# A change to a kernel

A Trainium2 kernel in raw Bass for eight cores. Each change is traced through the code before it is run; then its result is given, and at the end why.

## The inputs

From the reference program:

~~~python
kernel_name = 'mk_decoder_preln_d2_seqx_r4_1bd807'
~~~

The reference program's inputs, by name, type and shape, before any split over the cores:

~~~text
x: float32 [8, 256, 256]
ctx_1024: float32 [8, 77, 256]
mask_1x1xSxS2_fk1: float32 [1, 1, 256, 77]
L0_attn_w_qkv: float32 [768, 256]
L0_attn_b_qkv: float32 [768]
L0_attn_qn_w: float32 [16]
L0_attn_kn_w: float32 [16]
L0_attn_w_proj: float32 [256, 256]
L0_attn_b_proj: float32 [256]
L0_xattn_Wq: float32 [256, 256]
L0_xattn_Wk: float32 [256, 256]
L0_xattn_Wv: float32 [256, 256]
L0_xattn_gq: float32 [16]
L0_xattn_bq: float32 [16]
L0_xattn_gk: float32 [16]
L0_xattn_bk: float32 [16]
L0_xattn_Wo: float32 [256, 256]
L0_xattn_bo: float32 [256]
L0_ffn_centroids: float32 [16, 256]
L0_ffn_expert_biases: float32 [16]
L0_ffn_Wr: float32 [16, 256, 256]
L0_ffn_br: float32 [16, 256]
L0_ffn_Ws: float32 [2, 256, 256]
L0_ffn_bs: float32 [2, 256]
L1_attn_Wq: float32 [256, 256]
L1_attn_bq: float32 [256]
L1_attn_Wk: float32 [256, 256]
L1_attn_bk: float32 [256]
L1_attn_Wv: float32 [256, 256]
L1_attn_bv: float32 [256]
L1_attn_Wo: float32 [256, 256]
L1_attn_bo: float32 [256]
L1_attn_head_mask: float32 [16]
L1_xattn_wq_w: float32 [256, 256]
L1_xattn_wq_b: float32 [256]
L1_xattn_wk_w: float32 [256, 256]
L1_xattn_wk_b: float32 [256]
L1_xattn_wv_w: float32 [256, 256]
L1_xattn_wv_b: float32 [256]
L1_xattn_dense_w: float32 [256, 256]
L1_xattn_dense_b: float32 [256]
L1_ffn_sim_matrix: float32 [256, 8]
L1_ffn_gates: float32 [8]
L1_ffn_q_proj: float32 [8, 256, 128]
L1_ffn_k_proj: float32 [8, 256, 128]
L1_ffn_v_proj: float32 [8, 256, 128]
L1_ffn_o_proj: float32 [8, 128, 256]
~~~

## The kernel

This version passes the check below. Parts that the changes do not touch are left out, as marked.

~~~python
import numpy as np
from contextlib import ExitStack
import concourse.bass as bass
from concourse import mybir
fp32 = mybir.dt.float32
fp32r = mybir.dt.float32r
bf16 = mybir.dt.bfloat16
ALU = mybir.AluOpType
ACT = mybir.ActivationFunctionType
AX = mybir.AxisListType
CORES = 8
S, C = 256, 256
SK = 77
H, DH = 16, 16
P = 128
T = S // P
CT = C // P
HG = 4
G = H // HG
# ... lines 20 to 22 left out
N_ROUTED, N_ATTN = 16, 8
TILES_OF = (slice(0, 1), slice(1, 3))
# ... lines 25 to 30 left out
WARM = dict(a0_row=10, a0_norm=7, a0_between=2, a0_weights=5, a0_maxima=14, a0_columns=2, a0_rows=4, a0_group=4, x0_norm=14, x0_split=16, x0_scores=8,
            f0_norm=12, f0_end=26, a1_group=4, x1_norm=16, x1_project=3, x1_split=4, x1_shift=16, x1_group=2, f1_norm=10)
def wait_apart(engine):
    engine.nop(nofuse=True)
class Layer:
    def __init__(self, sync, gpsimd, tensor, scalar, vector):
        self.sync, self.gpsimd, self.tensor, self.scalar, self.vector = sync, gpsimd, tensor, scalar, vector
def tile(t):
    return slice(t * P, (t + 1) * P)
# ... lines 40 to 52 stand in the diff
        dve.wait_ge(shared.moments_done, n)
    def centre(self, dve, t):
        nc, shared = self.nc, self.shared
        if self.scaled:
            self.wait_scaled(dve, t)
            nc.vector.tensor_scalar(shared.xc[:, t], shared.x[:, t, :], shared.mean_var[:, t, 0:1], shared.rstd[:, t:t + 1],
# ... lines 59 to 64 stand in the diff
            n = self.tiles + t + 1
            pool.wait_ge(shared.moments_done, n)
            nc.gpsimd.tensor_scalar(shared.var_eps[:, t:t + 1], shared.mean_var[:, t, 1:2], LN_EPS, None, ALU.add).then_inc(shared.var_eps_done, 1)
            pool.wait_ge(shared.var_eps_done, n)
            nc.gpsimd.tensor_tensor(shared.rstd[:, t:t + 1], shared.var_eps[:, t:t + 1], shared.neg_half[:, 0:1], ALU.pow).then_inc(shared.rstd_done, 1)
            pool.wait_ge(shared.rstd_done, n)
    def scale_quickly(self, act, t):
        nc, shared, n = self.nc, self.shared, self.tiles + t + 1
        act.wait_ge(shared.moments_done, n)
        nc.scalar.activation(shared.var_eps[:, t:t + 1], shared.mean_var[:, t, 1:2], ACT.Ln, bias=shared.ln_eps[:, :]).then_inc(shared.var_eps_done, 1)
        act.wait_ge(shared.var_eps_done, n)
        nc.scalar.activation(shared.rstd[:, t:t + 1], shared.var_eps[:, t:t + 1], ACT.Exp, scale=-0.5).then_inc(shared.rstd_done, 1)
    def transpose(self, pe, bank, t):
        pe.wait_ge(self.shared.xc_done, self.tiles + t + 1)
        for c in range(CT):
            last = self.nc.tensor.transpose(bank[:, c, :], self.shared.xc[:, t, tile(c)], self.shared.ident[:, :])
        last.then_inc(self.shared.xc_t_in_psum, 1)
    def transposed(self, act, bank, t):
        act.wait_ge(self.shared.xc_t_in_psum, self.tiles + t + 1)
        self.nc.scalar.activation(self.shared.xc_t[:, :, tile(t)], bank, ACT.Copy).then_inc(self.shared.xc_t_done, 1)
    def wait_transposed(self, engine, t):
        engine.wait_ge(self.shared.xc_t_done, self.tiles + t + 1)
    def wait_scaled(self, engine, t):
        engine.wait_ge(self.shared.rstd_done, self.tiles + t + 1)
# ... lines 89 to 102 left out
def self_attention(nc, shared, name, norm, following, wqkv, wo, wait_weights, wait_late, wait_values, columns=None, values_bias=None, biases=None,
                   gains=None, wait_row=None, keys=None, opening=None, start_others=None, wait_copied=None):
    x = shared.x
    normed = gains is not None
    with ExitStack() as ctx:
        def sb(n, shape, dt=fp32):
            return ctx.enter_context(nc.sbuf_tensor(f"{name}_{n}", shape, dt))
        def ps(n, shape, dt=fp32):
            return ctx.enter_context(nc.psum_tensor(f"{name}_{n}", shape, dt))
        def signal(n):
            shared.signals.append(nc.alloc_semaphore(f"{name}_{n}"))
            return shared.signals[-1]
# ... lines 115 to 132 left out
        place = {n: ps(f"{'score' if n[0] == 's' else 'max'}_bank{n[1]}", [P, T, S]) for n in ("s0", "s1", "s2", "m0", "m1", "m2")}
        rows_bank = ps("rows_bank", [P, T, S])
        weighed_bank = ps("weighed_bank", [P, T, S])
        max_place = [place[n] for n in PLACE_OF_MAXIMA]
        score_place = [place[n] for n in PLACE_OF_SCORES]
        xn_bank = [place[f"s{t}"][:, 0, :].rearrange("p (c s) -> p c s", c=CT) for t in range(T)]
        qk_bank = [place[f"m{t}"] for t in range(T)]
        k_t_bank = [(place["m0"] if normed else weighed_bank)[:, 0, :], place["s2"][:, 0, :]]
        q_t_bank = [place["m2"][:, 0, :], rows_bank[:, 0, :]]
        v_bank = weighed_bank
        ctx_bank = place["s0"][:, :, :].rearrange("p t s -> p (t s)")
# ... lines 144 to 150 stand in the diff
        k_t_in_psum = signal("k_t_in_psum")
        q_t_in_psum = signal("q_t_in_psum")
        q_t_done = signal("q_t_done")
        k_t_done = [signal(f"k_t_done{m}") for m in range(CT)]
# ... lines 155 to 167 left out
        attn_in_psum = signal("attn_in_psum")
        den_done = signal("den_done")
        log_done = signal("log_done")
        recip_done = signal("recip_done")
# ... lines 172 to 177 stand in the diff
            ln_ms_done = signal("ln_ms_done")
            head_rs_done = signal("head_rs_done")
            key_gain_done = signal("key_gain_done")
            qk_scaled = signal("qk_scaled")
# ... lines 182 to 186 left out
        def gpsimd(pool):
            if opening:
                opening.gpsimd(pool)
                norm.scale(pool)
# ... lines 191 to 196 left out
            if normed:
                wait_late(pool)
                nc.gpsimd.tensor_tensor(key_gain[:, :], gains[:, 0:2], gains[:, 2:3].broadcast_to([P, 2]), ALU.mult).then_inc(key_gain_done, 1)
# ... lines 200 to 202 left out
            if not normed:
                wait_values(pool)
                pool.wait_ge(v_copied, 1)
                nc.gpsimd.tensor_tensor(v[:, :, :, 0:DH], v[:, :, :, 0:DH],
                                        values_bias.rearrange("p (h d) -> p h d", d=DH).unsqueeze(1).broadcast_to([P, T, H, DH]), ALU.add).then_inc(v_done, 1)
                pool.wait_ge(v_done, 1)
        def tensor(pe):
            def project_tokens(t):
                norm.wait_transposed(pe, t)
# ... lines 212 to 215 left out
            def transpose_qk(t):
                pe.wait_ge(qk_scaled, t + 1)
                for m in range(CT):
                    for which, bank, in_psum in ((1, k_t_bank[m], k_t_in_psum), (0, q_t_bank[m], q_t_in_psum)):
                        nc.tensor.transpose(bank[:, tile(t)], qk[:, t, which, tile(m)], shared.ident[:, :]).then_inc(in_psum, 1)
            def project_features(m, which):
                bank, in_psum = ((q_t_bank[m], q_t_in_psum), (k_t_bank[m], k_t_in_psum))[which]
# ... lines 223 to 233 left out
            def wait_max_place(n):
# ... lines 235 to 238 left out
                elif n <= 1:
                    norm.wait_transposed(pe, T - 1)
# ... lines 241 to 308 left out
                    for j in range(HG):
                        last = nc.tensor.matmul(attn_bank[g][32 * j:32 * j + 32, :], v[:, kt, head_of(g, j), :], probs[:, g * HG + j, kt, :],
                                                start=(kt == 0), stop=(kt == T - 1))
                last.then_inc(attn_in_psum, 1)
# ... lines 313 to 318 stand in the diff
                for t in range(T):
                    last = nc.tensor.matmul(out_bank[t], attn[:, g, tile(t)], wo[:, g, :], start=(g == 0), stop=(g == G - 1))
                    if g == G - 1:
                        last.then_inc(out_in_psum, 1)
# ... lines 323 to 325 left out
            norm.transpose(pe, xn_bank[0], 0)
            shared.keep_warm(weighed_bank[:, 0, :], f"{name}_between")
            norm.transpose(pe, xn_bank[1], 1)
            if normed:
# ... lines 330 to 337 left out
                shared.keep_warm(place["s1"][:, 0, :], f"{name}_split")
# ... lines 339 to 342 left out
                shared.keep_warm(place["s1"][:, 0, :], f"{name}_second")
# ... lines 344 to 348 left out
            else:
                wait_weights(pe)
                norm.wait_transposed(pe, T - 1)
# ... lines 352 to 385 left out
        def scalar(act):
# ... lines 387 to 395 left out
            def copy_q(m):
# ... lines 397 to 399 left out
                else:
                    act.wait_ge(q_t_in_psum, m + 1)
                    nc.scalar.activation(q_t[:, m, :], q_t_bank[m], ACT.Identity, bias=columns[:, m, 0:1]).then_inc(q_t_done, 1)
# ... lines 403 to 471 left out
        def vector(dve):
            def projected(t):
                dve.wait_ge(qk_in_psum, t + 1)
                norm.wait_scaled(dve, t)
                nc.vector.scalar_tensor_tensor(qk[:, t], qk_bank[t][:, :, :], rstd[:, t:t + 1], biases[:, 0:2 * C].rearrange("p (a c) -> p a c", a=2),
                                               ALU.mult, ALU.add).then_inc(qk_done, 1)
# ... lines 478 to 486 left out
            def values(t):
                dve.wait_ge(v_in_psum, T)
                dve.wait_ge(v_ones_done, 1)
                nc.vector.scalar_tensor_tensor(v[:, t, :, 0:DH], v_bank[:, t, :].rearrange("p (h d) -> p h d", d=DH), rstd[:, t:t + 1],
                                               biases[:, 2 * C:3 * C].rearrange("p (h d) -> p h d", d=DH), ALU.mult, ALU.add).then_inc(v_done, 1)
            def copy_keys(e):
                if normed:
                    dve.wait_ge(k_t_in_psum, CT * (T - 1) + 1)
                    dve.wait_ge(key_gain_done, 1)
                    nc.vector.tensor_scalar(k_t[e][:, 0, :], k_t_bank[0], key_gain[:, e:e + 1], None, ALU.mult).then_inc(k_t_done[0], 1)
                else:
                    dve.wait_ge(k_t_in_psum, 1)
                    nc.vector.tensor_scalar(k_t[e][:, 0, :], k_t_bank[0], shared.parity[:, e:e + 1], columns[:, 0, 1 + e:2 + e],
                                            ALU.mult, ALU.add).then_inc(k_t_done[0], 1)
            def maximum(n):
                dve.wait_ge(max_in_psum[n % HG], n // HG + 1)
                nc.vector.tensor_reduce(neg_max[:, :, n], max_place[n][:, :, :], AX.X, ALU.max, negate=True).then_inc(max_done, 1)
            def max_parts(g):
# ... lines 505 to 510 left out
                nc.vector.tensor_tensor(low, neg_max[:, :, heads(g)], high, ALU.subtract).then_inc(max_columns_done, 1)
# ... lines 512 to 515 left out
            def divide(g):
                dve.wait_ge(recip_done, g + 1)
                nc.vector.tensor_tensor(attn[:, g], attn_bank[g], den[:, g], ALU.mult).then_inc(attn_done, 1)
# ... lines 519 to 545 left out
            max_parts(2)
            maximum(14)
            maximum(15)
            denominator(0)
# ... lines 550 to 555 stand in the diff
            denominator(2)
            divide(2)
            denominator(3)
# ... lines 559 to 575 stand in the diff
        self.nc, self.shared, self.wkv, self.wq, self.gain, self.offset = nc, shared, wkv, wq, gain, offset
        self.k_t, self.v = shared.ctx_k_t, shared.ctx_v
        self.in_psum, self.copied, self.worked, self.normed, self.k_t_in_psum, self.k_t_done = (
            nc.alloc_semaphore(f"{name}_{n}") for n in
            ("kv_in_psum", "kv_copied", "kv_worked", "k_normed", "k_t_in_psum", "ctx_k_t_done"))
    def project(self, pe, bank):
        self.wait(pe)
        for c in range(CT):
            last = self.nc.tensor.matmul(bank[0:SK, :], self.shared.ctx_t[:, c, :], self.wkv[:, c, :], start=(c == 0), stop=(c == CT - 1))
        last.then_inc(self.in_psum, 1)
    def copy(self, act, bank):
        act.wait_ge(self.in_psum, 1)
        self.nc.scalar.activation(self.shared.ctx_kv[0:SK, :], bank[0:SK, :], ACT.Copy).then_inc(self.copied, 1)
    def prepare(self, pool):
        ops, shared = self.nc.gpsimd, self.shared
# ... lines 591 to 600 left out
        sums = shared.ctx_sums[0:SK, :]
# ... lines 602 to 621 left out
        ops.tensor_tensor(k, k, per_head(sums), ALU.mult).then_inc(self.normed, 1)
        pool.wait_ge(self.normed, 1)
        self.wait_wq(pool)
        wq = self.wq[:, :, :].rearrange("p c (h d) -> p (c h) d", d=DH)
# ... lines 626 to 643 left out
class ContextKeys:
    def __init__(self, nc, shared, name, wkv, wait, columns, values_bias):
        self.nc, self.shared, self.wkv, self.wait, self.columns, self.values_bias = nc, shared, wkv, wait, columns, values_bias
        self.k_t, self.v = shared.next_ctx_k_t, shared.next_ctx_v
        self.ones_done, self.in_psum, self.copied = (nc.alloc_semaphore(f"{name}_{n}") for n in ("ctx_ones_done", "kv_in_psum", "kv_copied"))
# ... lines 649 to 651 left out
    def project(self, pe, bank):
# ... lines 653 to 659 left out
        self.nc.tensor.matmul(bank[0:SK, C:2 * C], self.shared.ones[0:1, 0:SK], self.values_bias, start=False, stop=True).then_inc(self.in_psum, 1)
    def copy(self, dve, bank):
        dve.wait_ge(self.in_psum, 1)
        for m in range(CT):
            for e in range(2):
                self.nc.vector.tensor_scalar(self.k_t[:, e, m, :], bank[:, m * SK:(m + 1) * SK], self.shared.parity[:, e:e + 1],
                                             self.columns[:, m, 1 + e:2 + e], ALU.mult, ALU.add).then_inc(self.copied, 1)
        dve.wait_ge(self.ones_done, 1)
        self.nc.vector.tensor_copy(self.v[:, :, 0:DH], bank[0:SK, C:2 * C].rearrange("p (h d) -> p h d", d=DH)).then_inc(self.copied, 1)
    def wait_keys(self, pe):
        pe.wait_ge(self.copied, 2 * CT + 1)
def cross_attention(nc, shared, name, norm, following, keys, wq, wo, wait_late, columns, mask=None, at_start=None, at_end=None, w_split=None, router=None,
# ... lines 672 to 675 left out
    with ExitStack() as ctx:
        def sb(n, shape, dt=fp32):
            return ctx.enter_context(nc.sbuf_tensor(f"{name}_{n}", shape, dt))
        def ps(n, shape, dt=fp32):
            return ctx.enter_context(nc.psum_tensor(f"{name}_{n}", shape, dt))
        def signal(n):
            shared.signals.append(nc.alloc_semaphore(f"{name}_{n}"))
            return shared.signals[-1]
        xn_t, rstd = norm.xc_t, norm.rstd
# ... lines 685 to 703 left out
        pair_bank = [ps(f"pair_bank{n}", [P, 2, 2 * S]) for n in range(2)]
        score_bank = [pair_bank[0], pair_bank[1], tile_banks, q_banks] if masked else [pair_bank[0], tile_banks, pair_bank[1], pair_bank[0]]
        xn_bank = [b[:, 0:S].rearrange("p (c s) -> p c s", c=CT) for b in tile_bank]
        q_t_bank = [b[:, 0:S] for b in (q_bank if masked else tile_bank)]
# ... lines 708 to 714 stand in the diff
        q_in_psum = signal("q_in_psum")
        q_t_done = [signal(f"q_t_done{m}") for m in range(CT)]
        scores_in_psum = [signal(f"scores_in_psum{g}") for g in range(G)]
        probs_done = signal("probs_done")
        attn_in_psum = signal("attn_in_psum")
# ... lines 720 to 725 stand in the diff
            shifted_done = signal("shifted_done")
            last_shifted = signal("last_shifted")
            shifted_t_in_psum = signal("shifted_t_in_psum")
            den_done = signal("den_done")
# ... lines 730 to 738 left out
        def shift(engine, g):
            flat = "p t h s -> p (t h) s"
            return engine.tensor_tensor(shifted[:, g].rearrange(flat), masked_scores[:, g].rearrange(flat),
                                        neg_max[:, g].rearrange("p t h -> p (t h)").unsqueeze(2).broadcast_to([P, T * HG, SK]), ALU.add)
        def sync(sp):
            pass
        def gpsimd(pool):
# ... lines 746 to 751 left out
            else:
                norm.scale(pool)
            if at_end:
                at_end(pool)
        def tensor(pe):
            def project_tokens(t):
                norm.wait_transposed(pe, t)
                for c in range(CT):
                    last = nc.tensor.matmul(q_bank[t][:, 0:C], xn_t[:, c, tile(t)], wq[:, c, :], start=(c == 0), stop=(c == CT - 1))
                last.then_inc(q_in_psum, 1)
            def project_features(m):
                norm.wait_transposed(pe, T - 1)
                if m == 1:
                    pe.wait_ge(router.floor_done, 1)
                for c in range(CT):
                    last = nc.tensor.matmul(q_t_bank[m], wq[:, c, tile(m)], xn_t[:, c, :], start=(c == 0), stop=(c == CT - 1))
                last.then_inc(q_in_psum, 1)
            def transpose_q(t):
                pe.wait_ge(q_done, t + 1)
                if t == 0:
                    norm.wait_transposed(pe, T - 1)
# ... lines 773 to 826 left out
            def output_tile(g, t):
                pe.wait_ge(attn_done, g + 1)
                last = nc.tensor.matmul(out_bank[t], attn[:, g, tile(t)], wo[:, g, :], start=(g == 0), stop=(g == G - 1))
                if g == G - 1:
                    last.then_inc(out_in_psum, 1)
# ... lines 832 to 837 stand in the diff
            if masked:
                router.norms(pe)
            shared.keep_warm(pair_bank[0][:, 0, 0:S], f"{name}_norm")
            for t in range(T):
                norm.transpose(pe, xn_bank[t], t)
            wait_weights(pe)
            if masked:
                shared.keep_warm(pair_bank[0][:, 0, 0:S], f"{name}_project")
                for m in range(CT):
                    project_features(m)
                shared.keep_warm(pair_bank[0][:, 0, 0:S], f"{name}_split")
                softmax_scores()
                pe.wait_ge(masked_done, T)
                shared.keep_warm(pair_bank[0][:, 0, 0:S], f"{name}_shift")
# ... lines 852 to 883 left out
        def scalar(act):
            def square(t):
                act.wait_ge(q_in_psum, t + 1)
                norm.wait_scaled(act, t)
# ... lines 888 to 893 left out
            def copy_q(m):
                act.wait_ge(q_in_psum, m + 1)
                nc.scalar.activation(q_t[:, m, :], q_t_bank[m], ACT.Identity, bias=columns[:, m, 0:1]).then_inc(q_t_done[m], 1)
# ... lines 897 to 937 left out
        def vector(dve):
            def sum_squares(t):
                dve.wait_ge(sq_done, t + 1)
                nc.vector.tensor_reduce(head_ss[:, t, :], q_sq[:, t].rearrange("p (h d) -> p h d", d=DH), AX.X, ALU.add).then_inc(ss_done, 1)
            def scale_heads(t):
                dve.wait_ge(head_rs_done, t + 1)
                nc.vector.scalar_tensor_tensor(q[:, t].rearrange("p (h d) -> p h d", d=DH), q_bank[t][:, 0:C].rearrange("p (h d) -> p h d", d=DH),
                                               rstd[:, t:t + 1], head_rs[:, t, :].unsqueeze(2).broadcast_to([P, H, DH]), ALU.mult, ALU.mult)\
                    .then_inc(q_done, 1)
            def copy_q(m):
                if masked:
                    dve.wait_ge(q_in_psum, m + 1)
                    nc.vector.tensor_scalar(q_t[:, m, :], q_t_bank[m], columns[:, m, 0:1], None, ALU.add).then_inc(q_t_done[m], 1)
                else:
                    dve.wait_ge(q_t_in_psum, CT * (T - 1) + m + 1)
                    nc.vector.tensor_scalar(q_t[:, m, :], q_t_bank[m], columns[:, 0:1], columns[:, 1:2], ALU.mult, ALU.add).then_inc(q_t_done[m], 1)
            def mask_scores(g, t):
                dve.wait_ge(scores_in_psum[g], t + 1)
                nc.vector.scalar_tensor_tensor(masked_scores[:, g, t], token_scores[g][:, t], SCALE,
                                               mask[:, t, :].unsqueeze(1).broadcast_to([P, HG, SK]), ALU.mult, ALU.add).then_inc(masked_done, 1)
            def maxima(g):
                dve.wait_ge(masked_done, T * (g + 1))
                nc.vector.tensor_reduce(neg_max[:, g], masked_scores[:, g], AX.X, ALU.max, negate=True).then_inc(max_done, 1)
# ... lines 961 to 964 left out
            def divide(g):
                dve.wait_ge(recip_done, (1, 2, 2, 3)[g])
                nc.vector.tensor_tensor(attn[:, g], attn_bank[g], den[:, g], ALU.mult).then_inc(attn_done, 1)
            def copy_attn(g):
                dve.wait_ge(attn_in_psum, g + 1)
# ... lines 970 to 975 stand in the diff
                        mask_scores(g, t)
                    maxima(g)
                dve.wait_ge(max_done, G)
                shift(nc.vector, G - 1).then_inc(last_shifted, 1)
# ... lines 980 to 987 left out
            else:
                for t in range(T):
                    sum_squares(t)
                for t in range(T):
                    scale_heads(t)
# ... lines 993 to 998 stand in the diff
        return Layer(sync, gpsimd, tensor, scalar, vector)
BANKS = 4
EARLY_PAIRS = 2
ADDED_AT = 10
class ExpertWeights:
    def __init__(self, nc, weights, high, low, wait):
        self.nc, self.weights, self.high, self.low, self.wait = nc, weights, high, low, wait
        self.high_done = nc.alloc_semaphore("f0_w_high_done")
        self.low_done = nc.alloc_semaphore("f0_w_low_done")
    def round_high(self, act, pair):
        self.nc.scalar.activation(self.high[pair], self.weights[pair], ACT.Copy).then_inc(self.high_done, 1)
    def take_low(self, pool, pair):
        pool.wait_ge(self.high_done, pair + 1)
        self.nc.gpsimd.tensor_tensor(self.low[pair], self.weights[pair], self.high[pair].bitcast(fp32), ALU.subtract).then_inc(self.low_done, 1)
        pool.wait_ge(self.low_done, pair + 1)
def shared_and_routed_experts(nc, shared, name, norm, following, wait_weights, wait_shared, w_split, centroids, bias, ws, wb, at_end):
# ... lines 1015 to 1017 left out
    with ExitStack() as ctx:
        def sb(n, shape, dt=fp32):
            return ctx.enter_context(nc.sbuf_tensor(f"{name}_{n}", shape, dt))
        def ps(n, shape, dt=fp32):
            return ctx.enter_context(nc.psum_tensor(f"{name}_{n}", shape, dt))
        def signal(n):
            shared.signals.append(nc.alloc_semaphore(f"{name}_{n}"))
            return shared.signals[-1]
        xc, u_t, rstd = norm.xc, norm.xc_t, norm.rstd
# ... lines 1027 to 1075 left out
        def gpsimd(pool):
            constants = 0
            def constant(place, value):
                nonlocal constants
                constants += 1
                nc.gpsimd.memset(place, value).then_inc(constants_done, 1)
# ... lines 1082 to 1091 left out
        def tensor(pe):
            def route():
                norm.wait_transposed(pe, T - 1)
# ... lines 1095 to 1110 left out
            def biases():
# ... lines 1112 to 1162 left out
        def vector(dve):
# ... lines 1164 to 1167 left out
            def route():
                dve.wait_ge(logits_in_psum, 1)
                for t in range(T):
                    norm.wait_scaled(dve, t)
# ... lines 1172 to 1174 left out
                nc.vector.tensor_reduce(neg_top[:, :], logits[:, :, :], AX.X, ALU.max, negate=True).then_inc(neg_top_done, 1)
            def gate():
# ... lines 1177 to 1180 left out
                for t in range(T):
                    nc.vector.tensor_scalar(softmax[:, t, 0:N_ROUTED], exps[:, t, :], recip[:, t:t + 1], None, ALU.mult).then_inc(softmax_done, 1)
# ... lines 1183 to 1196 left out
                for t in range(T):
                    nc.vector.tensor_scalar(scaled_gates[:, t, :], gates[:, t, 0:N_ROUTED], rstd[:, t:t + 1], None, ALU.mult).then_inc(scaled_gates_done, 1)
            def add_u(t):
                nc.vector.scalar_tensor_tensor(acc[:, t, :], xc[:, t, :], rstd[:, t:t + 1], x[:, t, :], ALU.mult, ALU.add).then_inc(shared_added, 1)
# ... lines 1201 to 1205 left out
            def add_biases(t):
                dve.wait_ge(biases_in_psum, 1)
                dve.wait_ge(shared_added, T + t + 1)
                nc.vector.tensor_tensor(acc[:, t, :], bias_bank[:, t, :], acc[:, t, :], ALU.add).then_inc(shared_added, 1)
            def add_experts(n):
                e, t = 2 * (n // T), n % T
                dve.wait_ge(expert_in_psum, n + 1)
                for k in range(2):
# ... lines 1214 to 1223 left out
                    nc.vector.scalar_tensor_tensor(dst, expert_bank[n % BANKS][:, k * C:(k + 1) * C], scaled_gates[:, t, e + k:e + k + 1],
                                                   acc[:, t, :], ALU.mult, ALU.add).then_inc((first_added, pair_added)[k], 1)
# ... lines 1226 to 1244 left out
RING = 4
class Router:
    def __init__(self, nc, shared, sim, gate, wait, wait_ones):
        self.nc, self.shared, self.sim, self.gate, self.wait, self.wait_ones = nc, shared, sim, gate, wait, wait_ones
        self.sq_done, self.in_psum, self.floor_done, self.norm_done, self.sim_done, self.gate_done = (
            nc.alloc_semaphore(f"router_{n}") for n in ("sq_done", "in_psum", "floor_done", "norm_done", "sim_done", "gate_done"))
# ... lines 1251 to 1254 left out
    def norms(self, pe):
# ... lines 1256 to 1260 left out
    def floor(self, dve):
        dve.wait_ge(self.in_psum, 1)
        self.nc.vector.tensor_scalar(self.shared.sim_norm[:, :], self.bank, NORM_EPS ** 2, None, ALU.max).then_inc(self.floor_done, 1)
        dve.wait_ge(self.gate_done, 1)
        self.nc.vector.tensor_scalar(self.gate[:, :], self.gate[:, :], 1.0, None, ALU.add).then_inc(self.gate_done, 1)
# ... lines 1266 to 1268 left out
    def unit_columns(self, pool):
# ... lines 1270 to 1273 left out
        self.nc.gpsimd.tensor_tensor(self.sim[:, :, :], self.sim[:, :, :], self.shared.sim_norm[:, :].unsqueeze(1).broadcast_to([P, CT, N_ATTN]),
                                     ALU.mult).then_inc(self.sim_done, 1)
        pool.wait_ge(self.sim_done, 1)
def attention_of_experts(nc, shared, name, norm, router, wqkv, wo, causal, store, wait_weights, wait_constants):
    x = shared.x
    sim, gate = router.sim, router.gate
    with ExitStack() as ctx:
        def sb(n, shape, dt=fp32):
            return ctx.enter_context(nc.sbuf_tensor(f"{name}_{n}", shape, dt))
        def ps(n, shape, dt=fp32):
            return ctx.enter_context(nc.psum_tensor(f"{name}_{n}", shape, dt))
        def signal(n):
            shared.signals.append(nc.alloc_semaphore(f"{name}_{n}"))
            return shared.signals[-1]
        xc, u_t, rstd = norm.xc, norm.xc_t, norm.rstd
# ... lines 1289 to 1376 left out
        def gpsimd(pool):
            def token_norms():
# ... lines 1379 to 1384 left out
                nc.gpsimd.tensor_tensor(logit_scale[:, :], norm_recip[:, :], rstd[:, :], ALU.mult).then_inc(logit_scale_done, 1)
# ... lines 1386 to 1390 left out
        def tensor(pe):
            def route():
                norm.wait_transposed(pe, T - 1)
# ... lines 1394 to 1398 left out
            def project(t, i):
                use = t * N_ATTN + i
                bank = ring[use % RING][:, 0:3 * P]
                if use >= RING:
                    pe.wait_ge(ring_used, use - RING + 1)
                norm.wait_transposed(pe, T - 1 if use >= RING - T else t)
# ... lines 1405 to 1414 left out
            def attend(t):
# ... lines 1416 to 1418 left out
                tiles = TILES_OF[t]
# ... lines 1420 to 1474 left out
        def scalar(act):
            def square(t):
                norm.wait_scaled(act, t)
                nc.scalar.activation(un_sq[:, t, :], xc[:, t, :], ACT.Square, scale=rstd[:, t:t + 1], accum_out=norm_sq[:, t:t + 1]).then_inc(sq_done, 1)
# ... lines 1479 to 1506 left out
        def vector(dve):
            def choose():
# ... lines 1509 to 1511 left out
                for t in range(T):
                    nc.vector.scalar_tensor_tensor(logits[:, t, 0:N_ATTN], logits_bank[:, t, :], logit_scale[:, t:t + 1],
                                                   gate[:, :], ALU.mult, ALU.subtract).then_inc(logits_done, 1)
# ... lines 1515 to 1521 left out
                nc.vector.tensor_reduce(n_active[:, :], active[:, :, :], AX.X, ALU.add).then_inc(n_active_done, 1)
# ... lines 1523 to 1534 left out
                for t in range(T):
                    nc.vector.scalar_tensor_tensor(experts[:, t, :], fallback[:, t, :], inactive[:, t:t + 1], active[:, t, :],
                                                   ALU.mult, ALU.add).then_inc(experts_done, 1)
                for t in range(T):
                    dve.wait_ge(experts_done, t + 1)
                    nc.vector.tensor_scalar(scaled_experts[:, t, :], experts[:, t, :], rstd[:, t:t + 1], None, ALU.mult).then_inc(scaled_experts_done, 1)
                dve.wait_ge(scaled_experts_done, T)
            def route_logits():
                nc.vector.tensor_scalar(gated[:, :, :], logits[:, :, 0:N_ATTN], 0.0, None, ALU.max).then_inc(gated_done, 1)
                nc.vector.tensor_scalar(absent[:, :, :], experts[:, :, :], 1.0, 1e9, ALU.subtract, ALU.mult).then_inc(absent_done, 1)
                dve.wait_ge(gated_done, 1)
                nc.vector.tensor_tensor(gated_used[:, :, :], gated[:, :, :], experts[:, :, :], ALU.mult).then_inc(gated_used_done, 1)
                dve.wait_ge(absent_done, 1)
                dve.wait_ge(gated_used_done, 1)
                nc.vector.tensor_tensor(masked_logits[:, :, :], absent[:, :, :], gated_used[:, :, :], ALU.add).then_inc(masked_logits_done, 1)
                dve.wait_ge(masked_logits_done, 1)
                nc.vector.tensor_reduce(neg_top[:, :], masked_logits[:, :, :], AX.X, ALU.max, negate=True).then_inc(neg_top_done, 1)
            def route_weights():
# ... lines 1553 to 1555 left out
                for t in range(T):
                    nc.vector.scalar_tensor_tensor(weights[:, t, :], route_exps[:, t, :], route_recip[:, t:t + 1], experts[:, t, :],
                                                   ALU.mult, ALU.mult).then_inc(weights_done, 1)
            def add_projected(t, i):
# ... lines 1560 to 1563 left out
                if i == 0:
                    nc.vector.tensor_scalar(total_t, ring[use % RING][:, 0:3 * P], expert, None, ALU.mult).then_inc(ring_used, 1)
# ... lines 1566 to 1569 left out
            def maximum(t):
                tiles = TILES_OF[t]
# ... lines 1572 to 1576 left out
                nc.vector.tensor_reduce(neg_max[:, t:t + 1], scores[:, tiles, :], AX.XY, ALU.max, negate=True).then_inc(max_done, 1)
            def weights_of_outputs(t):
# ... lines 1579 to 1582 left out
                nc.vector.tensor_scalar(out_weights[:, t, :], weights[:, t, :], recip[:, t:t + 1], None, ALU.mult).then_inc(out_weights_done, 1)
                dve.wait_ge(out_weights_done, t + 1)
            def add_output(t, pair):
                use = PROJECTED + t * PAIRS + pair
                bank = ring[use % RING][:, :].rearrange("p (a c) -> p a c", a=2)
# ... lines 1588 to 1617 left out
def decoder(nc, w, out):
    with ExitStack() as ctx:
        def sb(n, shape, dt=fp32):
            return ctx.enter_context(nc.sbuf_tensor(n, shape, dt))
        class Shared:
            pass
        shared = Shared()
        shared.signals = []
        shared.x = sb("x_res", [P, T, C])
        shared.sim_sq = sb("sim_sq", [P, CT, N_ATTN])
        shared.sim_norm = sb("sim_norm", [P, N_ATTN])
        shared.stats = sb("stats", [P, T, 6])
        shared.mean_var = sb("mean_var", [P, T, 2])
        shared.var_eps = sb("var_eps", [P, T])
        shared.rstd = sb("rstd", [P, T])
        shared.xc = sb("xc", [P, T, C])
        shared.xc_t = sb("xc_t", [P, CT, S])
        shared.ident = sb("ident", [P, P])
        shared.ident_bf = sb("ident_bf", [P, P], bf16)
        shared.ones = sb("ones", [P, P])
        shared.neg_half = sb("neg_half", [P, T * H])
        shared.rms_eps = sb("rms_eps", [P, 1])
        shared.ln_eps = sb("ln_eps", [P, 1])
        shared.bias_row = shared.ident[:, DH:DH + 1]
        shared.ctx_t = sb("ctx_t", [P, CT, SK])
        shared.ctx_kv = sb("ctx_kv", [P, 2 * C])
        shared.ctx_work = sb("ctx_work", [P, C])
        shared.ctx_halves = sb("ctx_halves", [P, CT * H, DH // 2])
        shared.ctx_sums = sb("ctx_sums", [P, H])
        shared.wq_sums = sb("wq_sums", [P, CT * H])
        shared.ctx_k_t = sb("ctx_k_t", [P, 2, CT, SK])
        shared.ctx_v = sb("ctx_v", [SK, H, 2 * DH])
        shared.next_ctx_k_t = sb("next_ctx_k_t", [P, 2, CT, SK])
        shared.next_ctx_v = sb("next_ctx_v", [SK, H, 2 * DH])
        shared.selector = sb("selector", [P, P], bf16)
        warm = sb("warm", [P, S], bf16)
        row = sb("row", [P, ROW])
        biases = sb("biases", [P, 3 * C])
# ... lines 1656 to 1663 stand in the diff
                  ws=experts[:, CT * N_ROUTED * C:].rearrange("p (a c) -> p a c", a=CT))
# ... lines 1665 to 1671 stand in the diff
                  wqkv=experts[:, 0:size].rearrange("p (a e n d) -> p a e n d", a=CT, e=N_ATTN, n=3),
                  wo=experts[:, size:size + N_ATTN * C].rearrange("p (e c) -> p e c", e=N_ATTN))
        by_tile = "b (t p) c -> p (b t) c"
        loads = {
            "first": [(shared.x[:, :, :], w["x"].rearrange(by_tile, p=P))],
            "row": [(row[0:1, :], w["row"])],
            "columns": [(columns[:, :], w["columns"])],
            "next_keys": [(x1["wkv"][:, :, :], w["x1_wkv"])],
            "a0": [(a0["wqkv"][:, :, 0:2 * C], w["a0_wqkv"][:, :, 0:2 * C])],
            "a0_values": [(a0["wqkv"][:, :, 2 * C:3 * C], w["a0_wqkv"][:, :, 2 * C:3 * C])],
            "ctx": [
                (shared.ctx_t[:, :, :], w["ctx"][:, 0]),
# ... lines 1684 to 1691 stand in the diff
                (f0["centroids"][:, :, :], w["f0_centroids"]),
                (f0["bias"][:, :], w["f0_bias"].partition_broadcast(P)),
                (f0["wb"][:, :], w["f0_wb"]),
            ],
            "rest": [
                (a1["wqkv"][:, :, :], w["a1_wqkv"]),
                (a1["wo"][:, :, :], w["a1_wo"]),
# ... lines 1699 to 1705 stand in the diff
            ],
            "f1": [(f1["wqkv"], w["f1_wqkv"]), (f1["wo"], w["f1_wo"])],
        }
        loaded = {layer: nc.alloc_semaphore(f"loaded_{layer}") for layer in loads}
        shared.stats_done = nc.alloc_semaphore("stats_done")
        shared.moments_done = nc.alloc_semaphore("moments_done")
# ... lines 1712 to 1717 stand in the diff
        idents_done = nc.alloc_semaphore("idents_done")
        row_in_psum = nc.alloc_semaphore("row_in_psum")
        row_done = nc.alloc_semaphore("row_done")
        row_cleared = nc.alloc_semaphore("row_cleared")
        selector_done = nc.alloc_semaphore("selector_done")
        constants_done = nc.alloc_semaphore("constants_done")
        shared_weights_done = nc.alloc_semaphore("shared_weights_done")
        causal_done = nc.alloc_semaphore("causal_done")
        masks_done = nc.alloc_semaphore("masks_done")
        stored = nc.alloc_semaphore("stored")
        def start_loads(sp, *layers):
            for layer in layers:
                for dst, src in loads[layer]:
                    sp.dma_start(dst, src).then_inc(loaded[layer], 16)
        def wait_loaded(layer):
            return lambda engine: engine.wait_ge(loaded[layer], 16 * len(loads[layer]))
        def keep_warm(bank, place):
            for _ in range(WARM.get(place, 0)):
                nc.tensor.matmul(bank, warm[:, 0:P], warm[:, :], start=True, stop=True)
        shared.keep_warm = keep_warm
        class Opening:
# ... lines 1739 to 1789 left out
            def copy_row(act, banks, n):
                part = SPREAD[n]
                act.wait_ge(row_in_psum, n + 1)
                nc.scalar.activation(biases[:, part], banks[n][:, 0:part.stop - part.start], ACT.Copy).then_inc(row_done, 1)
        def prepare_shared_weights(pool):
            wait_loaded("f0")(pool)
            nc.gpsimd.tensor_tensor(f0["ws"], ws_pair[:, :, 0, :], ws_pair[:, :, 1, :], ALU.add).then_inc(shared_weights_done, 1)
            pool.wait_ge(shared_weights_done, 1)
            nc.gpsimd.tensor_scalar(f0["ws"], f0["ws"], 0.5, None, ALU.mult).then_inc(shared_weights_done, 1)
        def prepare_later_layers(pool):
# ... lines 1800 to 1805 left out
            nc.gpsimd.tensor_tensor(a1["wo"][:, :, :], a1["wo"][:, :, :], head_mask[:, :].unsqueeze(2).broadcast_to([P, G, C]), ALU.mult)\
                .then_inc(masks_done, 1)
            nc.gpsimd.tensor_scalar(x1["mask"][:, :, :], x1["mask"][:, :, :], -1e9, None, ALU.mult).then_inc(masks_done, 1)
# ... lines 1809 to 1813 left out
        def wait_next(engine):
            wait_loaded("next_keys")(engine)
            wait_loaded("columns")(engine)
            wait_loaded("row")(engine)
        keys0 = NormedContextKeys(nc, shared, "x0", x0["wkv"], x0["wq"], wait_loaded("ctx"), wait_loaded("x0"), columns[:, 7:9], columns[:, 9:11])
        keys1 = ContextKeys(nc, shared, "x1", x1["wkv"], wait_next, of_x1, row[0:1, 3 * C:4 * C])
# ... lines 1820 to 1826 stand in the diff
            engine.wait_ge(shared_weights_done, 2)
        def wait_constants(engine):
            engine.wait_ge(causal_done, 3)
        def run(layers, closing=None):
            with nc.Block() as block:
                @block.sync
                def _(sp):
                    for layer in layers:
                        layer.sync(sp)
# ... lines 1836 to 1838 left out
                def _(pool):
                    for layer in layers:
                        layer.gpsimd(pool)
                @block.tensor
                def _(pe):
                    for layer in layers:
                        layer.tensor(pe)
                @block.scalar
                def _(act):
                    for layer in layers:
                        layer.scalar(act)
# ... lines 1850 to 1853 left out
        def wait_all(sp):
            sp.wait_ge(stored, 16 * T)
            for layer in loads:
                wait_loaded(layer)(sp)
        def wait_late(engine):
            wait_loaded("a0_late")(engine)
            wait_loaded("columns")(engine)
        def wait_copied(engine):
            engine.wait_ge(keys0.copied, 1)
        with ExitStack() as split:
            high = [split.enter_context(nc.sbuf_tensor(f"f0_w_high{n}", [P, CT, 2 * C], fp32r))[:, :, :] for n in range(EARLY_PAIRS)]
            low = [split.enter_context(nc.sbuf_tensor(f"f0_w_low{n}", [P, CT, 2 * C], fp32r))[:, :, :] for n in range(EARLY_PAIRS)]
# ... lines 1866 to 1871 left out
            first = [
                self_attention(nc, shared, "a0", norms[0], norms[1], keys=keys0, opening=Opening, wait_weights=wait_loaded("a0"), wait_late=wait_late,
                               wait_row=wait_row, wait_values=wait_loaded("a0_values"), wait_copied=wait_copied, **a0),
                cross_attention(nc, shared, "x0", norms[1], norms[2], keys0, x0["wq"], x0["wo"], wait_loaded("x0_late"), columns[:, 5:7],
                                at_end=at_end, w_split=w_split, next_keys=keys1, wait_weights=keys0.wait_queries),
                shared_and_routed_experts(nc, shared, "f0", norms[2], norms[3], wait_loaded("f0"), wait_shared_weights, w_split,
# ... lines 1878 to 1882 left out
        run([
            self_attention(nc, shared, "a1", norms[3], norms[4], start_others=lambda sp: start_loads(sp, "f1"),
                           wait_weights=wait_loaded("rest"), wait_late=wait_masks, wait_values=wait_loaded("rest"), **a1),
            cross_attention(nc, shared, "x1", norms[4], norms[5], keys1, x1["wq"], x1["wo"], wait_loaded("rest"), of_x1, mask=x1["mask"], router=router,
# ... lines 1887 to 1890 left out
def laid_out(inputs):
# ... lines 1892 to 1918 left out
    columns = np.concatenate([
# ... lines 1920 to 1965 left out
~~~

## The check

Each version is built for the chip and then run in the instruction-level simulator with its race detector on. The run must end, and the outputs must be finite and agree with the reference within bounds. A version can fail by a data race, a semaphore race, a deadlock, NaN or inf, wrong values, a read of memory that it has not written, or a refusal by the build. The simulator fills memory that was never written with NaN and refuses most reads of bytes that still belong to an earlier tile.

## Change 1, to the kernel above

~~~diff
--- before.py
+++ after.py
@@ -40,13 +40,15 @@
 def heads(g):
     return slice(g * HG, (g + 1) * HG)
 class Norm:
-    def __init__(self, nc, shared, layer, scaled=False):
-        self.nc, self.shared, self.scaled = nc, shared, scaled
+    def __init__(self, nc, shared, layer, scaled=False, from_parts=False):
+        self.nc, self.shared, self.scaled, self.from_parts = nc, shared, scaled, from_parts
         self.tiles = T * layer
         self.xc, self.xc_t, self.rstd = shared.xc, shared.xc_t, shared.rstd
     def moments(self, dve, t):
         nc, shared, n = self.nc, self.shared, self.tiles + t + 1
-        nc.vector.bn_stats(shared.stats[:, t], shared.x[:, t, :]).then_inc(shared.stats_done, 1)
+        if self.from_parts:
+            dve.wait_ge(shared.xc_done, n)
+        nc.vector.bn_stats(shared.stats[:, t], (shared.xc if self.from_parts else shared.x)[:, t, :]).then_inc(shared.stats_done, 1)
         dve.wait_ge(shared.stats_done, n)
         wait_apart(dve)
         nc.vector.bn_aggr(shared.mean_var[:, t], shared.stats[:, t]).then_inc(shared.moments_done, 1)
@@ -59,6 +61,13 @@
                                     ALU.subtract, ALU.mult).then_inc(shared.xc_done, 1)
         else:
             nc.vector.tensor_scalar(shared.xc[:, t], shared.x[:, t, :], shared.mean_var[:, t, 0:1], None, ALU.subtract).then_inc(shared.xc_done, 1)
+    def centre_again(self, dve, t):
+        nc, shared = self.nc, self.shared
+        dve.wait_ge(shared.xc_t_in_psum, self.tiles + t + 1)
+        nc.vector.tensor_scalar(shared.xc[:, t], shared.x[:, t, :], shared.mean_var[:, t, 0:1], None, ALU.subtract).then_inc(shared.centred_again, 1)
+    def centre_parts(self, dve, bank, t):
+        nc, shared = self.nc, self.shared
+        nc.vector.scalar_tensor_tensor(shared.xc[:, t], bank[:, 0:C], bank[:, C:C + 1], shared.xc[:, t], ALU.add, ALU.add).then_inc(shared.xc_done, 1)
     def scale(self, pool):
         nc, shared = self.nc, self.shared
         for t in range(T):
@@ -144,7 +153,8 @@
         row_banks = [b[:, :, :].rearrange("p t s -> p (t s)") for b in (place["m2"], rows_bank)]
         max_rows_bank = rows_bank[:, 0, 0:S // 2].bitcast(bf16)
         attn_bank = [weighed_bank[:, 0, :], weighed_bank[:, 0, :], weighed_bank[:, 0, :], place["s1"][:, 0, :]]
-        out_bank = [place["s2"][:, 0, :], rows_bank[:, 0, :]]
+        outputs = C + 1 if following.from_parts else C
+        out_bank = [b[:, :, :].rearrange("p t s -> p (t s)")[:, 0:outputs] for b in (place["s2"], rows_bank)]
         keys_bank = place["m0"][:, 0, 0:CT * SK].rearrange("p (m s) -> p m s", m=CT)
         qk_in_psum = signal("qk_in_psum")
         qk_done = signal("qk_done")
@@ -172,6 +182,10 @@
         attn_done = signal("attn_done")
         out_in_psum = signal("out_in_psum")
         x_done = signal("x_done")
+        if following.from_parts:
+            wo_sums = sb("wo_sums", [P, G])
+            sums_done = signal("sums_done")
+            means_done = signal("means_done")
         if normed:
             sq_done = signal("sq_done")
             ms_done = signal("ms_done")
@@ -313,6 +327,8 @@
             def output(g):
                 if g == 0:
                     wait_late(pe)
+                    if following.from_parts:
+                        pe.wait_ge(means_done, 1)
                     pe.wait_ge(max_rows_done, G)
                     pe.wait_ge(probs_done, H - 4)
                 pe.wait_ge(attn_done, g + 1)
@@ -550,6 +566,9 @@
             maximum(12)
             maximum(13)
             max_parts(3)
+            if following.from_parts:
+                wait_late(dve)
+                negative_means(nc, dve, wo, wo_sums, sums_done, means_done)
             divide(0)
             denominator(1)
             divide(1)
@@ -559,17 +578,28 @@
             divide(3)
             finish_layer(nc, dve, x, out_bank, out_in_psum, x_done, following)
         return Layer(sync, gpsimd, tensor, scalar, vector)
+def negative_means(nc, dve, wo, sums, sums_done, means_done):
+    nc.vector.tensor_reduce(sums[:, :], wo[:, :, 0:C], AX.X, ALU.add).then_inc(sums_done, 1)
+    dve.wait_ge(sums_done, 1)
+    nc.vector.tensor_scalar(wo[:, :, C], sums[:, :], -1.0 / C, None, ALU.mult).then_inc(means_done, 1)
 def finish_layer(nc, dve, x, out_bank, out_in_psum, x_done, following):
+    if following.from_parts:
+        for t in range(T):
+            dve.wait_ge(out_in_psum, t + 1)
+            following.centre_parts(dve, out_bank[t], t)
+        for t in range(T):
+            following.moments(dve, t)
+        for t in range(T):
+            nc.vector.tensor_tensor(x[:, t, :], out_bank[t][:, 0:C], x[:, t, :], ALU.add).then_inc(x_done, 1)
+        dve.wait_ge(x_done, T)
+        return
     for t in range(T):
         dve.wait_ge(out_in_psum, t + 1)
-        nc.vector.tensor_tensor(x[:, t, :], out_bank[t], x[:, t, :], ALU.add).then_inc(x_done, 1)
+        nc.vector.tensor_tensor(x[:, t, :], out_bank[t][:, 0:C], x[:, t, :], ALU.add).then_inc(x_done, 1)
         dve.wait_ge(x_done, t + 1)
         following.moments(dve, t)
-        if not following.scaled:
-            following.centre(dve, t)
-    if following.scaled:
-        for t in range(T):
-            following.centre(dve, t)
+    for t in range(T):
+        following.centre(dve, t)
 class NormedContextKeys:
     def __init__(self, nc, shared, name, wkv, wq, wait, wait_wq, gain, offset):
         self.wait, self.wait_wq = wait, wait_wq
@@ -708,7 +738,7 @@
         next_bank = pair_bank[1][:, 1, :]
         if router:
             router.bank = q_bank[1][:, 0:N_ATTN]
-        out_bank = [pair_bank[1][:, t, 0:C] for t in range(T)]
+        out_bank = [pair_bank[1][:, t, 0:C + 1] for t in range(T)]
         attn_bank = [pair_bank[0][:, 0, 0:S], pair_bank[0][:, 1, 0:S], tile_bank[0][:, 0:S], tile_bank[1][:, 0:S]] if masked else [b[:, 0:S] for b in 2 * q_bank]
         token_scores = [b[:, :, 0:HG * SK].rearrange("p t (h s) -> p t h s", s=SK) for b in score_bank]
         key_scores = [b[0:SK, :, :].rearrange("p a (h s) -> p (a h) s", s=S) for b in score_bank]
@@ -720,6 +750,9 @@
         attn_done = signal("attn_done")
         out_in_psum = signal("out_in_psum")
         x_done = signal("x_done")
+        wo_sums = sb("wo_sums", [P, G])
+        sums_done = signal("sums_done")
+        means_done = signal("means_done")
         if masked:
             masked_done = signal("masked_done")
             max_done = signal("max_done")
@@ -832,6 +865,7 @@
             def output(g):
                 if g == 0:
                     wait_late(pe)
+                    pe.wait_ge(means_done, 1)
                     pe.wait_ge(probs_done, 2 if masked else 3)
                 for t in range(T):
                     output_tile(g, t)
@@ -970,6 +1004,10 @@
                 nc.vector.tensor_scalar(attn[:, g], attn_bank[g], shared.bias_row, None, ALU.add).then_inc(attn_done, 1)
             if masked:
                 router.floor(dve)
+                for t in range(T):
+                    norm.centre_again(dve, t)
+                wait_late(dve)
+                negative_means(nc, dve, wo, wo_sums, sums_done, means_done)
                 copy_q(1)
                 for g in range(G):
                     for t in range(T):
@@ -993,6 +1031,8 @@
                 for m in range(CT):
                     copy_q(m)
                 next_keys.copy(dve, next_bank)
+                wait_late(dve)
+                negative_means(nc, dve, wo, wo_sums, sums_done, means_done)
                 for g in range(G):
                     copy_attn(g)
             finish_layer(nc, dve, x, out_bank, out_in_psum, x_done, following)
@@ -1656,8 +1696,8 @@
         columns = sb("columns", [P, COLUMNS])
         shared.parity = columns[:, 0:2]
         of_a1, of_x1 = (columns[:, 11 + n * 3 * CT:11 + (n + 1) * 3 * CT].rearrange("p (m n) -> p m n", m=CT) for n in range(2))
-        a0 = dict(wqkv=sb("a0_wqkv", [P, CT, 3 * C]), biases=biases, wo=sb("a0_wo", [P, G, C]), gains=columns[:, 2:5])
-        x0 = dict(wq=sb("x0_wq", [P, CT, C]), wkv=sb("x0_wkv", [P, CT, 2 * C]), wo=sb("x0_wo", [P, G, C]))
+        a0 = dict(wqkv=sb("a0_wqkv", [P, CT, 3 * C]), biases=biases, wo=sb("a0_wo", [P, G, C + 1]), gains=columns[:, 2:5])
+        x0 = dict(wq=sb("x0_wq", [P, CT, C]), wkv=sb("x0_wkv", [P, CT, 2 * C]), wo=sb("x0_wo", [P, G, C + 1]))
         experts = sb("experts", [P, CT * (N_ROUTED + 1) * C])
         f0 = dict(centroids=sb("f0_centroids", [P, CT, N_ROUTED]), bias=sb("f0_bias", [P, N_ROUTED]), wb=sb("f0_wb", [N_ROUTED + 2, C]),
                   wr=experts[:, 0:CT * N_ROUTED * C].rearrange("p (a e c) -> p a e c", a=CT, e=N_ROUTED),
@@ -1665,7 +1705,7 @@
         ws_pair = sb("f0_ws_pair", [P, CT, 2, C])
         a1 = dict(wqkv=sb("a1_wqkv", [P, CT, 3 * C]), wo=sb("a1_wo", [P, G, C]), columns=of_a1, values_bias=sb("a1_values_bias", [P, C])[:, :])
         head_mask = sb("a1_head_mask", [P, G])
-        x1 = dict(wq=sb("x1_wq", [P, CT, C]), wkv=sb("x1_wkv", [P, CT, 2 * C]), wo=sb("x1_wo", [P, G, C]),
+        x1 = dict(wq=sb("x1_wq", [P, CT, C]), wkv=sb("x1_wkv", [P, CT, 2 * C]), wo=sb("x1_wo", [P, G, C + 1]),
                   mask=sb("x1_mask", [P, T, SK]))
         size = 3 * CT * N_ATTN * P
         f1 = dict(sim=sb("f1_sim", [P, CT, N_ATTN]), gate=sb("f1_gate", [P, N_ATTN]), causal=sb("f1_causal", [P, 3, P]),
@@ -1684,8 +1724,8 @@
                 (x0["wkv"][:, :, :], w["x0_wkv"]),
             ],
             "x0": [(x0["wq"][:, :, :], w["x0_wq"])],
-            "a0_late": [(a0["wo"][:, :, :], w["a0_wo"])],
-            "x0_late": [(x0["wo"][:, :, :], w["x0_wo"])],
+            "a0_late": [(a0["wo"][:, :, 0:C], w["a0_wo"])],
+            "x0_late": [(x0["wo"][:, :, 0:C], w["x0_wo"])],
             "f0": [
                 (f0["wr"], w["f0_wr"]),
                 (ws_pair[:, :, :, :], w["f0_ws"]),
@@ -1699,7 +1739,7 @@
                 (a1["values_bias"], w["a1_bv"].partition_broadcast(P)),
                 (head_mask[:, :], w["a1_head_mask"]),
                 (x1["wq"][:, :, :], w["x1_wq"]),
-                (x1["wo"][:, :, :], w["x1_wo"]),
+                (x1["wo"][:, :, 0:C], w["x1_wo"]),
                 (x1["mask"][:, :, :], w["x1_mask"].rearrange("(t p) s -> p t s", p=P)),
                 (f1["sim"][:, :, :], w["f1_sim"]),
                 (f1["gate"][:, :], w["f1_gates"].partition_broadcast(P)),
@@ -1712,6 +1752,7 @@
         shared.var_eps_done = nc.alloc_semaphore("var_eps_done")
         shared.rstd_done = nc.alloc_semaphore("rstd_done")
         shared.xc_done = nc.alloc_semaphore("xc_done")
+        shared.centred_again = nc.alloc_semaphore("centred_again")
         shared.xc_t_in_psum = nc.alloc_semaphore("xc_t_in_psum")
         shared.xc_t_done = nc.alloc_semaphore("xc_t_done")
         warm_ready = nc.alloc_semaphore("warm_ready")
@@ -1820,7 +1861,7 @@
         router = Router(nc, shared, f1["sim"], f1["gate"], wait_loaded("rest"), lambda pe: pe.wait_ge(causal_done, 3))
         def wait_row(engine):
             engine.wait_ge(row_done, 2)
-        norms = [Norm(nc, shared, n, scaled=n in (3, 4)) for n in range(6)]
+        norms = [Norm(nc, shared, n, scaled=n in (3, 4), from_parts=n in (1, 2, 5)) for n in range(6)]
         def wait_masks(engine):
             engine.wait_ge(masks_done, 2)
         def wait_shared_weights(engine):
~~~

### Trace

1. Hunks in order.
 - `Norm`: new `from_parts`. `moments` takes `bn_stats` from `xc` after an `xc_done` wait. New `centre_again` (DVE, xc, `centred_again`) and `centre_parts` (DVE, reads bank columns 0:257 and xc, increments `xc_done`).
 - `self_attention`: `out_bank` becomes 257 columns of `s2` and `rows_bank` if `following.from_parts`. New `wo_sums`, `sums_done`, `means_done`. PE waits `means_done`; DVE calls `negative_means` after `max_parts(3)`.
 - `finish_layer`: the from_parts path does centre_parts, then moments, and only then the two x additions. The other path centres after both tiles.
 - `cross_attention`: `out_bank` of 257 columns, sums and means, PE wait, `centre_again` if masked.
 - Buffers: `wo` of a0, x0 and x1 becomes [P, G, 257], with loads into 0:C. `centred_again` is allocated, and norms 1, 2, 5 are from_parts.

2. Algebra. The added column is -sum(wo row)/C, so bank column C holds minus the mean of the output row. `centre_parts` forms out - mean(out) + xc. That is the centred new x when xc holds the centred old x.
 - For a0, norm 0 is unscaled, so xc = x - mean.
 - For x0, norm 1 left centred values in xc.
 - For x1, norm 4 is scaled, and `centre_again` rewrites xc from x and `mean_var` first.
 - Variance from xc equals variance from x. The values agree.

3. Does anything read the new column unwritten? Column C of `wo` is written by `negative_means`; PE waits `means_done` 1 before the first output matmul. `wait_late(dve)` precedes the reduce, and `sums_done` is waited before its use. a1's `wo` stays at C columns: norm 4 is not from_parts, so `outputs` is C there. Each matmul has matching widths.

4. Operand legality. 257 fp32 is 1028 bytes, inside one 2 KiB bank, under the 512-column limit. `centre_parts` has one PSUM tensor, `bank[:, 0:C]`; `bank[:, C:C+1]` is a pointer scalar, which the Trainium skill (PSUM) does not count against the one-PSUM-tensor rule. The other tensor, xc, is in SBUF.

5. Deadlock? In a0, `negative_means` precedes `divide(0)`, and output(0) already needs `attn_done` 1 from it, so the new wait adds no cycle beyond a load of a0_late. In x1, `centre_again` follows `router.floor`, which raises `floor_done` before waiting for `xc_t_in_psum` 9 and 10. The transposes need nothing from those later DVE lines. No cycle appears.

6. `centre_again` writes xc while something still reads it? Its wait is on `xc_t_in_psum`, incremented by the last transpose of tile t, and matmuls complete in order on PE. Its result is read by `centre_parts` with no wait on `centred_again`. The later `attn_done` increments on DVE pass through PE to `out_in_psum`, which DVE waits for; the existing counted waits such as `xc_done` at tiles + 1 likewise need DVE increments to arrive in order. The two accesses are separated by that chain.

7. Now the moved read of `out_bank`. Formerly tile t's order was: addition reading `out_bank[t]`, wait `x_done`, moments, centre, `xc_done`. So any PE work behind `xc_done` T came after both reads of the output banks. Now `xc_done` is raised by `centre_parts`; after that come four statistics instructions, then
 `nc.vector.tensor_tensor(x[:, t, :], out_bank[t][:, 0:C], x[:, t, :], ALU.add)`.
 The final `dve.wait_ge(x_done, T)` holds DVE alone. Can PE of the next layer reach those banks first?

8. Banks for a0. The `place` comprehension makes s0, s1, s2, m0, m1, m2, then rows_bank and weighed_bank, each [P, 2, 256] fp32 = 2 KiB. That is all eight banks: s2 third (bank 2), rows_bank seventh (bank 6) if they are placed in order. `out_bank` = banks 2 and 6.

9. Banks for x0. The ExitStack of a0 is closed when its function returns, so x0 reuses the same PSUM. In the masked form of this function (x1), `tile_banks` and `q_banks` are used as score banks in [:, :, 0:HG*SK] form alongside pair banks of [P, 2, 512], two banks each. They exist before `pair_bank` (their allocation lines are left out, but `score_bank` and `xn_bank` use them). With two pair banks of 4 KiB each, the total is again eight. So tile and q hold banks 0 to 3, and pair banks 4 to 7. Bank 2 is `q_bank[0]` or, if q comes first, `tile_bank[0]`.

10. First case: q at banks 2 and 3. PE transposes wait `xc_done` 3 and 4, raised by `centre_parts`. ACT copies wait `xc_t_in_psum`, and `project_tokens(0)` waits only `norm.wait_transposed(pe, t)` before writing `q_bank[t][:, 0:C]`, bank 2. The chain DVE centre_parts, PE, ACT, PE contains no signal issued after the x addition of tile 0. Second case: the transpose itself writes bank 2 after `xc_done` 3. Either way a PE write and the DVE read of s2 are unordered.

11. Does a Block barrier part the layers? The list `first` holds a0, x0 and f0, and each engine's function in `run` walks all layers inside one `nc.Block`. There is no boundary between a0 and x0. `wait_weights` for x0 is `keys0.wait_queries`, a wait on prepared keys and queries; its body is left out, but a0's `x_done` is a local signal of a0 and is not passed to it. The part of x0's PE code after `wait_weights` is partly left out, which leaves a little doubt.

12. Severity. The PSUM page of the Trainium skill says a TensorE write with a VectorE read on one bank and quadrant must be kept apart by semaphores. Here a start matmul could also replace a0's output before x is updated.

13. The later borders have the same shape: x0's outputs lie in `pair_bank[1]`, read after `xc_done` while f0's PE is released; f0's banks are left out. x1 to f1 likewise.

14. Weighing. Algebra, shapes and waits on weights hold. The deferred residual addition loses the order that `xc_done` used to give over PSUM reuse, at a0 to x0 first. Wrong values could follow on a slow DVE, but the unordered pair exists on every schedule. The forecast is a data race on a PSUM bank.

Verdict before the run: it fails with a data race (chance of passing: 17 in 100).

### Result

The version failed with a data race.

~~~text
PsumBankConflict: PSUM bank conflict (core 0): PE WRITE(x0_q_banks) and the earlier DVE READ(a0_score_bank2) both use PSUM bank 2, partitions 0-31, and nothing orders them: the earlier instruction is DVE instruction #60 and engine PE is only synchronized with DVE instructions through #55.
Prior Instruction I-1218 : DVE TensorTensor wait:S[moments_done]>=4 out=[dt.float32@x_res_set:[[512, 128], [1, 256]]] in=[dt.float32@a0_score_bank2_set:[[512, 128], [1, 256]], dt.float32@x_res_set:[[512, 128], [1, 256]]] op=AluOpType.add  update:S[a0_x_done]++1
Current Instruction I-583 :  PE Matmult wait:S[xc_t_done]>=3 out=[dt.float32@x0_q_banks_set:[[1024, 128], [1, 256]]] in=[dt.float32@x0_wq_set:[[512, 128], [1, 256]], dt.float32@xc_t_set:[[512, 128], [1, 128]]] start_tensor_calc=True stop_tensor_calc=False tile_size=(128, 128) tile_position=(0, 0) 
~~~

## Trying a fix

Steps 7 and 10 found this: I-583 writes `x0_q_banks` behind `xc_t_done` 3, while I-1218, DVE #60, reads `a0_score_bank2`, bank 2; PE knows DVE only through #55. Projections need a wait for `x_done`. `wait_transposed` supplies it for x0, f0 and f1, leaving transposes early.

~~~diff
--- before.py
+++ after.py
@@ -44,4 +44,5 @@
         self.nc, self.shared, self.scaled, self.from_parts = nc, shared, scaled, from_parts
         self.tiles = T * layer
+        self.added = None
         self.xc, self.xc_t, self.rstd = shared.xc, shared.xc_t, shared.rstd
     def moments(self, dve, t):
@@ -94,4 +95,6 @@
     def wait_transposed(self, engine, t):
         engine.wait_ge(self.shared.xc_t_done, self.tiles + t + 1)
+        if self.added is not None:
+            engine.wait_ge(self.added, T)
     def wait_scaled(self, engine, t):
         engine.wait_ge(self.shared.rstd_done, self.tiles + t + 1)
@@ -184,4 +187,5 @@
         x_done = signal("x_done")
         if following.from_parts:
+            following.added = x_done
             wo_sums = sb("wo_sums", [P, G])
             sums_done = signal("sums_done")
@@ -754,4 +758,5 @@
         sums_done = signal("sums_done")
         means_done = signal("means_done")
+        following.added = x_done
         if masked:
             masked_done = signal("masked_done")
~~~

Both additions must now finish before any projection in x0, f0 or f1, and they need nothing from the next layer, so no cycle arises. In x0 the transposes use banks 0 and 1, apart from banks 2 and 6. The main risk is at f0 and f1: their bank layouts are left out, and a transpose or other PE write ahead of `wait_transposed` may reach banks 6 or 7, which x0 and x1 still read. Chance of passing: 70 in 100.

The patched version passed the check.

The run bears out the cause: with the waits in place, no conflict is reported at any border. The patch cures the fault but adds more order than needed: every `wait_transposed` call under norms 1, 2 and 5 waits for both additions, though `project_tokens(0)` needs only tile 0's. At x0, for one, tile 1's addition, which reads another bank, can no longer overlap that projection. The waits at f0 and f1 were not tested alone, and banks 0 and 1 were inferred from left-out allocations; no chip ran the patched version.

## Why change 1 failed

The rule is the Trainium skill's PSUM page: a TensorE write and a VectorE read of one bank and quadrant need a semaphore between them. Before the change each tile's addition preceded its `centre`, so `xc_done` itself covered that bank's last read. A chip is exposed too: overlap raises `PSUM_COLLISION`, and an early start matmul would overwrite a0's output before x receives it. How often the timing would hit was not measured.

The trace in hindsight. The forecast of a data race was right. Step 10 decided it, and its first case is the reported pair. Step 9 rested on left-out allocations; the message settles that q holds bank 2. Step 11 rested on the unseen body of `wait_queries` and the unseen call that runs `first`; the message shows that nothing there supplies the order. Step 13's borders, x0 to f0 and x1 to f1, stay open for the failing version, which stopped earlier. The patched version adds waits there too, so its pass does not tell whether those borders raced. It does show that no early transpose, which the new waits leave free, meets a report.

To carry over. When a read of a PSUM bank is moved behind the semaphore that releases the next layer, follow that semaphore to the next access of the same physical bank and quadrant by another engine, under whatever new name, and look for a wait that cannot pass before the moved read has completed: on a signal of that read, or of work ordered after it.
